# A change to a kernel

A Trainium2 kernel in Tile for eight cores. Each change is traced through the code before it is run; then its result is given, and at the end why.

## The inputs

From the reference program:

~~~python
kernel_name = 'mk_adaln_ffn_d2_seqx_r8_3965dc'
~~~

The reference program's inputs, by name, type and shape, before any split over the cores:

~~~text
x: bfloat16 [8, 128, 128]
cond_8: bfloat16 [8, 8]
L0_cond_W_base: bfloat16 [128, 128]
L0_cond_b_base: bfloat16 [128]
L0_cond_As: bfloat16 [8, 16, 128]
L0_cond_Bs: bfloat16 [8, 128, 16]
L0_ffn_router_w: bfloat16 [8, 128]
L0_ffn_w1: bfloat16 [8, 512, 128]
L0_ffn_b1: bfloat16 [8, 512]
L0_ffn_w2: bfloat16 [8, 128, 512]
L0_ffn_b2: bfloat16 [8, 128]
L1_cond_W_up: bfloat16 [8, 256, 128]
L1_cond_b_up: bfloat16 [8, 256]
L1_cond_W_gate: bfloat16 [8, 256, 128]
L1_cond_b_gate: bfloat16 [8, 256]
L1_cond_W_down: bfloat16 [8, 128, 256]
L1_cond_b_down: bfloat16 [8, 128]
L1_ffn_Wg: bfloat16 [128, 8]
L1_ffn_W1: bfloat16 [8, 128, 512]
L1_ffn_b1: bfloat16 [8, 512]
L1_ffn_W2: bfloat16 [8, 512, 128]
L1_ffn_b2: bfloat16 [8, 128]
~~~

## The kernel

This version passes the check below. Lines that stand in the diff are not repeated here, as marked.

~~~python
import concourse.bass as bass
from concourse import mybir
from concourse.masks import make_identity
A = mybir.ActivationFunctionType
O = mybir.AluOpType
E = mybir.EngineType
BF = mybir.dt.bfloat16
# ... lines 8 to 13 stand in the diff
    nc = tc.nc
    out = outs[0]
    ins = {k: v[tuple(slice(None) for _ in v.shape)] for k, v in ins.items()}
    with tc.sbuf_pool(name="sb", bufs=1) as P, tc.psum_pool(name="ps", bufs=1) as Q:
# ... lines 18 to 24 stand in the diff
        bs_n = sb("bs_n", [128, 8, 16])
        w_er = sb("w_er", [128, 1])
        condr = sb("condr", [1, 8])
        padA = sb("padA", [128, 896])
        rw_n, b1r, b2r, bbase = padA[:, 0:128], padA[:, 128:640], padA[:, 640:768], padA[:, 768:896]
        padB = sb("padB", [128, 2176])
        B1r, B2r, bd_r = padB[:, 0:512], padB[:, 1152:2176], padB[:, 512:640]
        bu_r, bg_r = padB[:, 640:896], padB[:, 896:1152]
        w1n = [sb(f"w1n{e}", [128, 4, 128]) for e in range(8)]
        w2n = [sb(f"w2n{e}", [128, 512]) for e in range(8)]
        wu_n = sb("wu_n", [128, 2, 128])
        wg_n = sb("wg_n", [128, 2, 128])
        wd_n = sb("wd_n", [128, 256])
        wgs = sb("wgs", [128, 8])
        W1 = [sb(f"W1_{q}", [128, 2, 512]) for q in range(4)]
        W2 = [sb(f"W2_{q}", [128, 2, 4, 128]) for q in range(4)]
        idf = sb("idf", [128, 128], F32)
        idb = sb("idb", [128, 128])
        sel = sb("sel", [128, 8, 128])
        ones = sb("ones", [128, 128])
        LT = sb("LT", [128, 128])
        LA = sb("LA", [128, 8, 128])
        wdg = sb("wdg", [128, 2, 128], F32)
        wgd = sb("wgd", [128, 128])
        gbp = sb("gbp", [128, 128])
        warm = sb("warm", [128, 128])
        bsT = sb("bsT", [128, 128])
        weh = sb("weh", [128, 128])
        wel = sb("wel", [128, 128])
        xT = sb("xT", [128, 128])
        xch = sb("xch", [128, 128])
        xcl = sb("xcl", [128, 128])
# ... lines 57 to 65 stand in the diff
        x1h = sb("x1h", [128, 128])
# ... lines 67 to 397 stand in the diff
                cc.wait_inc(recv, 16, acquire=[every[:]])
            nc.sync.dma_start(out=out.rearrange("r (a b) f -> (r a) (b f)", b=8), in_=every[:].rearrange("p r f -> p (r f)"))
~~~

## The check

Each version is built for the chip and then run in the instruction-level simulator with its race detector on. The run must end, and the outputs must be finite and agree with the reference within bounds. A version can fail by a data race, a semaphore race, a deadlock, NaN or inf, wrong values, a read of memory that it has not written, or a refusal by the build. The simulator fills memory that was never written with NaN and refuses most reads of bytes that still belong to an earlier tile. Tile gives a tile its slot at its first write; tiles of one tag take their slots in the order in which the code first writes them, while other ready work may be reordered; a deadlock over slots is found when the kernel is built.

## Change 1, to the kernel above

~~~diff
--- before.py
+++ after.py
@@ -8,6 +8,98 @@
 F32 = mybir.dt.float32
 ALL8 = ("core_a", "core_b", "hbm")
 GROUPS = [list(range(8))]
+LAT = {
+    ("PE", "PE"): 0.0, ("PE", "ACT"): 0.2, ("PE", "DVE"): 0.2, ("ACT", "PE"): 0.19, ("DVE", "PE"): 0.15,
+    ("POOL", "PE"): 0.15, ("DVE", "ACT"): 0.13, ("ACT", "DVE"): 0.15, ("DVE", "DVE"): 0.13, ("ACT", "ACT"): 0.15,
+}
+class Late:
+    def __init__(self, make, root=None, idx=None):
+        self.make, self.root, self.idx, self.tile = make, root, idx, None
+    def __getitem__(self, idx):
+        if Late.emitting:
+            return self.get()[idx]
+        return Late(None, self, idx)
+    def get(self):
+        if self.root is not None:
+            return self.root.get()[self.idx]
+        if self.tile is None:
+            self.tile = self.make()
+        return self.tile
+Late.emitting = False
+def real(x):
+    return x.get() if isinstance(x, Late) else x
+class Plan:
+    def __init__(self):
+        self.ops = []
+    def op(self, eng, dur, fn, r=(), w=(), bank=(), at=0.0, boost=0.0):
+        self.ops.append(dict(eng=eng, dur=dur, fn=fn, r=tuple(r), w=tuple(w), bank=tuple(bank), at=at, boost=boost, deps={}))
+    def order(self):
+        ops = self.ops
+        wr, rd, bk = {}, {}, {}
+        for i, o in enumerate(ops):
+            def dep(j, data):
+                p = ops[j]
+                lat = LAT.get((p["eng"], o["eng"]), 0.15)
+                if not data and p["eng"] == o["eng"]:
+                    lat = 0.0
+                o["deps"][j] = max(o["deps"].get(j, 0.0), lat)
+            for k in o["r"]:
+                for j in wr.get(k, ()):
+                    dep(j, True)
+            for k in o["w"]:
+                for j in wr.get(k, ()):
+                    dep(j, False)
+                for j in rd.get(k, ()):
+                    dep(j, False)
+            for b in o["bank"]:
+                seen = bk.setdefault(b, [])
+                for j in reversed(seen):
+                    dep(j, ops[j]["eng"] != o["eng"])
+                    if ops[j]["eng"] != "PE":
+                        break
+                seen.append(i)
+            for k in o["w"]:
+                wr[k] = [i]
+                rd[k] = []
+            for k in o["r"]:
+                rd.setdefault(k, []).append(i)
+        tail = [0.0] * len(ops)
+        for i in range(len(ops) - 1, -1, -1):
+            o = ops[i]
+            tail[i] += o["dur"]
+            for j, lat in o["deps"].items():
+                tail[j] = max(tail[j], tail[i] + lat)
+        prio = [t + o["boost"] for t, o in zip(tail, ops)]
+        users = [[] for _ in ops]
+        left = [len(o["deps"]) for o in ops]
+        for i, o in enumerate(ops):
+            for j in o["deps"]:
+                users[j].append(i)
+        ready = {i: o["at"] for i, o in enumerate(ops) if not left[i]}
+        free, start, out = {}, [0.0] * len(ops), []
+        est_at = [o["at"] for o in ops]
+        while ready:
+            best = {}
+            for i, t in ready.items():
+                t = max(t, free.get(ops[i]["eng"], 0.0))
+                best.setdefault(ops[i]["eng"], []).append((t, i))
+            picks = []
+            for c in best.values():
+                t0 = min(c)[0]
+                picks.append(min(((-prio[i], t, i) for t, i in c if t <= t0 + 0.05)))
+            _, t, i = min(picks, key=lambda p: (p[1], p[2]))
+            del ready[i]
+            start[i] = t
+            free[ops[i]["eng"]] = t + ops[i]["dur"]
+            out.append(i)
+            for u in users[i]:
+                est_at[u] = max(est_at[u], t + ops[i]["dur"] + ops[u]["deps"][i])
+                left[u] -= 1
+                if not left[u]:
+                    ready[u] = est_at[u]
+        assert len(out) == len(ops)
+        self.start = start
+        return sorted(out, key=lambda i: start[i]), start
 def input_shard_spec():
     return {"x": (ALL8, None, None), "cond_8": (ALL8, None)}
 def kernel(tc, ins, outs):
@@ -18,7 +110,7 @@
         def sb(name, shape, dt=BF):
             return P.tile(shape, dt, name=name)
         def ps(name, shape, bank, dt=F32):
-            return Q.tile(shape, dt, name=name, offset=2048 * bank)
+            return Late(lambda: Q.tile(shape, dt, name=name, offset=2048 * bank))
         x_tc = sb("x_tc", [128, 128])
         wbase = sb("wbase", [128, 128])
         as_n = sb("as_n", [128, 128])
@@ -57,9 +149,10 @@
         rwT = sb("rwT", [128, 8])
         b1c = sb("b1c", [128, 4, 8], F32)
         wT = [sb(f"wT{e}", [128, 8, 128]) for e in range(8)]
-        yv = [sb(f"yv{i}", [128, 128]) for i in range(2)]
-        dg = sb("dg", [128, 8, 128])
-        ye = sb("ye", [128, 8, 128])
+        yv = [sb(f"yv{i}", [128, 128]) for i in range(8)]
+        dg = [sb(f"dg{i}", [128, 128]) for i in range(8)]
+        ye = [sb(f"ye{i}", [128, 4, 128]) for i in range(2)]
+        ids = sb("ids", [128, 8])
         dm = [sb(f"dm{i}", [128, 128]) for i in range(8)]
         g = sb("g", [128, 8], F32)
         gT = sb("gT", [128, 128])
@@ -67,331 +160,342 @@
         x1l = sb("x1l", [128, 128])
         wuT = sb("wuT", [128, 6, 128])
         bdc = sb("bdc", [128, 1])
-        hb = [sb(f"h{i}", [128, 4, 128]) for i in range(3)]
-        hg = [sb(f"hg{i}", [128, 4, 128]) for i in range(6)]
+        hb = [[sb(f"h{i}_{j}", [128, 128]) for j in range(4)] for i in range(3)]
+        hg = [sb(f"hg{i}", [128, 4, 128]) for i in range(8)]
         cmax = sb("cmax", [1, 8], F32)
         cidx = sb("cidx", [1, 8], mybir.dt.uint32)
         lg = sb("lg", [128, 8], F32)
         m8 = sb("m8", [128, 8], F32)
         th = sb("th", [128, 8], F32)
         ee = sb("ee", [128, 8], F32)
-        zz = sb("zz", [128, 4], F32)
-        sil = sb("sil", [128, 2, 128], F32)
-        hid = sb("hid", [128, 2, 128], F32)
-        hidb = sb("hidb", [128, 2, 128])
+        em = sb("em", [128, 8], F32)
+        zz = [sb(f"zz{i}", [128, 1], F32) for i in range(4)]
+        sil = [sb(f"sil{j}", [128, 128], F32) for j in range(2)]
+        hid = [sb(f"hid{j}", [128, 128], F32) for j in range(2)]
+        hidb = [sb(f"hidb{j}", [128, 128]) for j in range(2)]
         xc1 = sb("xc1", [128, 128])
         sc = sb("sc", [128, 8], F32)
         nsc = sb("nsc", [128, 8], F32)
         G = sb("G", [128, 8], F32)
-        cnt = sb("cnt", [128, 8, 2], F32)
-        cn2 = sb("cn2", [128, 8], F32)
-        gm = sb("gm", [128, 8], F32)
+        cnt = [sb(f"cnt{e}", [128, 2], F32) for e in range(8)]
+        gm = [sb(f"gm{e}", [128, 1], F32) for e in range(8)]
         ob = sb("ob", [128, 128])
         every = sb("every", [128, 8, 128])
         jv = [sb(f"jv{i}", [128, 1024]) for i in range(2)]
         ja = [sb(f"ja{i}", [128, 512]) for i in range(2)]
         def dummies(n, bank):
             if n:
-                d = ps("dum", [128, 128], bank)
+                d = Q.tile([128, 128], F32, name="dum", offset=2048 * bank)
                 for _ in range(n):
                     nc.tensor.matmul(d[:], lhsT=warm[:], rhs=warm[:], start=True, stop=True)
+        plan = Plan()
+        Late.emitting = False
+        op = plan.op
+        N1 = 0.062
+        def mm(out, lhsT, rhs, start, stop, r, bank, n=128, w=(), f32=False, at=0.0, boost=0.0):
+            def emit():
+                nc.tensor.matmul(real(out), lhsT=lhsT, rhs=rhs, start=start, stop=stop, skip_group_check=True)
+            op("PE", max(0.03, N1 * n / 128) * (4 if f32 else 1), emit, r=r, w=w, bank=bank, at=at, boost=boost)
+        def tr(out, in_, ident, r, bank, n=128, at=0.0):
+            op("PE", max(0.03, N1 * n / 128), lambda: nc.tensor.transpose(real(out), in_, ident), r=r, bank=bank, at=at)
+        def act(dur, fn, r=(), w=(), bank=(), **k):
+            op("ACT", dur, fn, r=r, w=w, bank=bank, **k)
+        def dve(dur, fn, r=(), w=(), bank=(), **k):
+            op("DVE", dur, fn, r=r, w=w, bank=bank, **k)
+        def pool(dur, fn, r=(), w=(), **k):
+            op("POOL", dur, fn, r=r, w=w, **k)
+        V, S, T, PL = nc.vector, nc.scalar, nc.tensor, nc.gpsimd
         with tc.manual_schedule():
-            nc.vector.memset(warm[:], 0.0)
-            nc.vector.memset(padA[:].bitcast(F32), 0.0)
+            V.memset(warm[:], 0.0)
             make_identity(nc, idf[:])
-            nc.gpsimd.memset(padB[:].bitcast(F32), 0.0)
-            nc.vector.memset(ones[:].bitcast(F32), 0.0)
-            nc.vector.memset(ones[0:1], 1.0)
-            nc.vector.tensor_copy(idb[:], idf[:])
+            V.memset(padA[:].bitcast(F32), 0.0)
+            V.memset(ones[:].bitcast(F32), 0.0)
+            V.memset(ones[0:1], 1.0)
+            V.tensor_copy(idb[:], idf[:])
             nc.sync.dma_start(out=bs_n[:], in_=ins["L0_cond_Bs"].rearrange("e o r -> o e r"))
-            nc.scalar.dma_start(out=w_er[:], in_=ins["cond_8"][0].unsqueeze(1).to_broadcast([8, 16]))
-            nc.sync.dma_start(out=x_tc[:], in_=ins["x"][0])
-            nc.scalar.dma_start(out=as_n[:], in_=ins["L0_cond_As"].rearrange("e r c -> (e r) c"))
-            nc.scalar.dma_start(out=wbase[:], in_=ins["L0_cond_W_base"])
-            nc.scalar.preload_act_table_set("silu_and_others")
-            nc.gpsimd.dma_start(out=bbase[0:1], in_=ins["L0_cond_b_base"].unsqueeze(0))
-            nc.gpsimd.dma_start(out=rw_n[0:8], in_=ins["L0_ffn_router_w"])
-            nc.gpsimd.dma_start(out=b1r[0:8], in_=ins["L0_ffn_b1"])
-            nc.gpsimd.dma_start(out=condr[:], in_=ins["cond_8"])
-            nc.gpsimd.dma_start(out=b2r[0:8], in_=ins["L0_ffn_b2"])
+            S.dma_start(out=x_tc[:], in_=ins["x"][0])
+            S.dma_start(out=wbase[:], in_=ins["L0_cond_W_base"])
+            nc.sync.dma_start(out=as_n[:], in_=ins["L0_cond_As"].rearrange("e r c -> (e r) c"))
+            S.preload_act_table_set("silu_and_others")
+            PL.dma_start(out=w_er[:], in_=ins["cond_8"][0].unsqueeze(1).to_broadcast([8, 16]))
+            PL.dma_start(out=bbase[0:1], in_=ins["L0_cond_b_base"].unsqueeze(0))
+            PL.dma_start(out=rw_n[0:8], in_=ins["L0_ffn_router_w"])
+            PL.dma_start(out=b1r[0:8], in_=ins["L0_ffn_b1"])
+            PL.dma_start(out=condr[:], in_=ins["cond_8"])
+            PL.dma_start(out=b2r[0:8], in_=ins["L0_ffn_b2"])
             for e in range(8):
                 nc.sync.dma_start(out=w1n[e][:], in_=ins["L0_ffn_w1"][e].rearrange("(p j) c -> p j c", j=4))
                 nc.sync.dma_start(out=w2n[e][:], in_=ins["L0_ffn_w2"][e])
-            nc.gpsimd.memset(gbp[:].bitcast(F32), 0.0)
-            nc.gpsimd.memset(LT[:].bitcast(F32), 0.0)
-            nc.gpsimd.memset(LA[64:128].bitcast(F32), 0.0)
-            nc.gpsimd.memset(wdg[:], 0.0)
-            nc.gpsimd.memset(wgd[:].bitcast(F32), 0.0)
-            nc.gpsimd.memset(sel[:].bitcast(F32), 0.0)
-            nc.gpsimd.dma_start(out=wgs[:], in_=ins["L1_ffn_Wg"])
-            nc.gpsimd.dma_start(out=B1r[0:8], in_=ins["L1_ffn_b1"])
-            nc.gpsimd.dma_start(out=B2r[0:1], in_=ins["L1_ffn_b2"].rearrange("e h -> (e h)").unsqueeze(0))
-            nc.gpsimd.tensor_copy(sel[0:8], idf[0:8, 0:8].unsqueeze(2).to_broadcast([8, 8, 128]))
-            nc.gpsimd.tensor_copy(sel[32:40], idf[32:40, 32:40].unsqueeze(2).to_broadcast([8, 8, 128]))
-            nc.gpsimd.tensor_copy(wgd[:, 0:8], wgs[:])
-            nc.gpsimd.tensor_copy(wgd[:, 32:40], wgs[:])
-            dummies(34, 6)
-            pt = ps("pt", [128, 1024], 0, BF)
-            nc.tensor.transpose(pt[:, 0:128], bs_n[:].rearrange("o e r -> o (e r)"), idb[:])
-            nc.vector.tensor_scalar(bsT[:], pt[:, 0:128], w_er[:, 0:1], 2.0, O.mult, O.mult)
-            nc.tensor.transpose(pt[:, 128:256], x_tc[:], idb[:])
-            nc.vector.tensor_copy(xT[:], pt[:, 128:256])
+            PL.memset(padB[:].bitcast(F32), 0.0)
+            PL.dma_start(out=wgs[:], in_=ins["L1_ffn_Wg"])
+            PL.dma_start(out=B1r[0:8], in_=ins["L1_ffn_b1"])
+            PL.dma_start(out=B2r[0:1], in_=ins["L1_ffn_b2"].rearrange("e h -> (e h)").unsqueeze(0))
+            PL.memset(gbp[:].bitcast(F32), 0.0)
+            dummies(26, 6)
+            t_w = [4.0 + 0.8 * e for e in range(8)]
+            pool(0.1, lambda: PL.memset(LT[:].bitcast(F32), 0.0), w=["LT"], at=6.5)
+            pool(0.45, lambda: PL.memset(LA[64:128].bitcast(F32), 0.0), w=["LAz"])
+            pool(0.24, lambda: PL.memset(wdg[:], 0.0), w=["wdg"])
+            pool(0.1, lambda: PL.memset(wgd[:].bitcast(F32), 0.0), w=["wgd"])
+            pool(0.1, lambda: PL.tensor_tensor(ids[:], idb[:, 0:8], idb[:, 32:40], O.add), w=["ids"])
+            pool(0.98, lambda: PL.tensor_copy(sel[:], ids[:].unsqueeze(2).to_broadcast([128, 8, 128])), r=["ids"], w=["sel"])
+            pool(0.13, lambda: PL.tensor_copy(wgd[:, 0:8], wgs[:]), w=["wgd"])
+            pool(0.13, lambda: PL.tensor_copy(wgd[:, 32:40], wgs[:]), w=["wgd"])
+            pt = ps("pt", [128, 256], 6, BF)
+            pt2 = ps("pt2", [128, 128], 7, BF)
+            tr(pt[:, 0:128], bs_n[:].rearrange("o e r -> o (e r)"), idb[:], (), [6], at=2.7)
+            dve(0.19, lambda: V.tensor_scalar(bsT[:], pt[:, 0:128], w_er[:, 0:1], 2.0, O.mult, O.mult), w=["bsT"], bank=[6], at=2.9)
+            tr(pt2[:], x_tc[:], idb[:], (), [7], at=2.8)
+            dve(0.13, lambda: V.tensor_copy(xT[:], pt2[:]), w=["xT"], bank=[7])
             pw = ps("pw", [128, 128], 6)
-            nc.tensor.matmul(pw[:], lhsT=wbase[:], rhs=idb[:], start=True, stop=False)
-            nc.tensor.matmul(pw[:], lhsT=as_n[:], rhs=bsT[:], start=False, stop=True)
-            nc.scalar.activation(weh[:], pw[:], A.Copy)
-            pr = ps("pr", [128, 40], 4, BF)
-            nc.tensor.transpose(pr[:, 0:8], rw_n, idb[:, 0:8])
+            mm(pw[:], wbase[:], idb[:], True, False, (), [6], at=3.6)
+            mm(pw[:], as_n[:], bsT[:], False, True, ["bsT"], [6], at=3.2)
+            act(0.16, lambda: S.activation(weh[:], pw[:], A.Copy), w=["weh"], bank=[6])
+            dve(0.2, lambda: V.tensor_tensor(wel[:], pw[:], weh[:], O.subtract), r=["weh"], w=["wel"], bank=[6])
+            px = ps("px", [128, 128], 7)
+            mm(px[:], bbase, ones[:], True, False, (), [7], at=3.6)
+            mm(px[:], weh[:], xT[:], False, True, ["weh", "xT"], [7])
+            act(0.16, lambda: S.activation(xch[:], px[:], A.Copy), w=["xch"], bank=[7])
+            mm(px[:], wel[:], xT[:], False, True, ["wel", "xT"], [7])
+            dve(0.2, lambda: V.tensor_tensor(xcl[:], px[:], xch[:], O.subtract), r=["xch"], w=["xcl"], bank=[7])
+            pr = ps("pr", [128, 40], 6, BF)
+            tr(pr[:, 0:8], rw_n, idb[:, 0:8], (), [6], n=8, at=4.5)
             for j in range(4):
-                nc.tensor.transpose(pr[:, 8 + 8 * j:16 + 8 * j], b1r[:, j::4], idb[:, 0:8])
-            px = ps("px", [128, 128], 7)
-            nc.tensor.matmul(px[:], lhsT=bbase, rhs=ones[:], start=True, stop=False)
-            nc.tensor.matmul(px[:], lhsT=weh[:], rhs=xT[:], start=False, stop=True)
-            nc.vector.tensor_tensor(wel[:], pw[:], weh[:], O.subtract)
-            nc.scalar.activation(xch[:], px[:], A.Copy)
-            nc.vector.tensor_copy(b1c[:], pr[:, 8:40].rearrange("p (j e) -> p j e", j=4))
-            nc.vector.tensor_copy(rwT[:], pr[:, 0:8])
-            def transp(e, split=False):
-                t = ps(f"t{e}", [128, 8, 128], e % 2, BF)
-                for j in range(4):
-                    nc.tensor.transpose(t[:, j], w1n[e][:, j], idb[:])
-                if split:
-                    nc.vector.tensor_copy(wT[e][:, 0:4], t[:, 0:4])
-                for j in range(4):
-                    nc.tensor.transpose(t[:, 4 + j], w2n[e][:, j::4], idb[:])
-                if split:
-                    nc.vector.tensor_copy(wT[e][:, 4:8], t[:, 4:8])
+                tr(pr[:, 8 + 8 * j:16 + 8 * j], b1r[:, j::4], idb[:, 0:8], (), [6], n=8, at=5.0)
+            dve(0.1, lambda: V.tensor_copy(b1c[:], pr[:, 8:40].rearrange("p (j e) -> p j e", j=4)), w=["b1c"], bank=[6])
+            dve(0.07, lambda: V.tensor_copy(rwT[:], pr[:, 0:8]), w=["rwT"], bank=[6])
+            def transp(e):
+                if e == 0:
+                    ta, tb = ps("t0a", [128, 4, 128], 0, BF), ps("t0b", [128, 4, 128], 1, BF)
+                    ba, bb = 0, 1
                 else:
-                    nc.vector.tensor_copy(wT[e][:], t[:])
-            def up(e, dve=()):
-                u = ps(f"u{e}", [128, 4, 128], 2 + e % 2)
-                h = hb[e % 3]
-                for j in range(4):
-                    nc.tensor.matmul(u[:, j], lhsT=wT[e][:, j], rhs=xch[:], start=True, stop=True)
-                for j in range(4):
-                    if j in dve:
-                        nc.vector.tensor_scalar(h[:, j], u[:, j], b1c[:, j, e:e + 1], 0.0, O.add, O.max)
+                    t = ps(f"t{e}", [128, 8, 128], e % 2, BF)
+                    ta, tb, ba, bb = t[:, 0:4], t[:, 4:8], e % 2, e % 2
+                for j in range(4):
+                    tr(ta[:, j], w1n[e][:, j], idb[:], (), [ba], at=t_w[e])
+                if e == 0:
+                    dve(0.33, lambda: V.tensor_copy(wT[e][:, 0:4], ta[:]), w=["w1T0"], bank=[ba])
+                for j in range(4):
+                    tr(tb[:, j], w2n[e][:, j::4], idb[:], (), [bb], at=t_w[e] + 0.4)
+                if e == 0:
+                    dve(0.33, lambda: V.tensor_copy(wT[e][:, 4:8], tb[:]), w=["w2T0"], bank=[bb])
+                else:
+                    dve(0.6, lambda: V.tensor_copy(wT[e][:], t[:]), w=[f"w1T{e}", f"w2T{e}"], bank=[ba])
+            def up(e):
+                if e == 7:
+                    ua, ub = ps("u7a", [128, 2, 128], 3), ps("u7b", [128, 2, 128], 2)
+                    uj = [ua[:, 0], ua[:, 1], ub[:, 0], ub[:, 1]]
+                    bj = [3, 3, 2, 2]
+                else:
+                    u = ps(f"u{e}", [128, 4, 128], 2 + e % 2)
+                    uj = [u[:, j] for j in range(4)]
+                    bj = [2 + e % 2] * 4
+                for j in range(4):
+                    mm(uj[j], wT[e][:, j], xch[:], True, True, [f"w1T{e}", "xch"], [bj[j]])
+                for j in range(4):
+                    h = hb[e % 3][j]
+                    if (e == 7 and j >= 2) or e in DVE_RELU:
+                        dve(0.26, lambda h=h, j=j: V.tensor_scalar(h[:], real(uj[j]), b1c[:, j, e:e + 1], 0.0, O.add, O.max), r=["b1c"], w=[f"h{e % 3}.{j}"], bank=[bj[j]])
                     else:
-                        nc.scalar.activation(h[:, j], u[:, j], A.Relu, bias=b1c[:, j, e:e + 1])
-            y4 = ps("y4", [128, 4, 128], 4)
+                        act(0.25, lambda h=h, j=j: S.activation(h[:], real(uj[j]), A.Relu, bias=b1c[:, j, e:e + 1]), r=["b1c"], w=[f"h{e % 3}.{j}"], bank=[bj[j]])
             def down(e):
-                y = y4[:, e % 4]
-                h = hb[e % 3]
-                for j in range(4):
-                    nc.tensor.matmul(y, lhsT=h[:, j], rhs=wT[e][:, 4 + j], start=(j == 0), stop=(j == 3))
-                nc.vector.tensor_copy(yv[e % 2][:], y)
+                b = 4 if e % 2 == 0 else 6
+                y = ps(f"y{e}", [128, 128], b)
+                for j in range(4):
+                    mm(y[:], hb[e % 3][j][:], wT[e][:, 4 + j], j == 0, j == 3, [f"w2T{e}", f"h{e % 3}.{j}"], [b])
+                dve(0.2, lambda: V.tensor_copy(yv[e][:], y[:]), w=[f"yv{e}"], bank=[b])
+            DVE_RELU = (5,)
+            pl = ps("pl", [128, 8], 7)
+            mm(pl[:], xch[:], rwT[:], True, False, ["xch", "rwT"], [7], n=8)
+            mm(pl[:], xcl[:], rwT[:], False, True, ["xcl", "rwT"], [7], n=8)
+            dve(0.07, lambda: V.tensor_copy(lg[:], pl[:]), w=["lg"], bank=[7])
+            dve(0.08, lambda: V.max(m8[:], lg[:]), r=["lg"], w=["m8"])
+            dve(0.13, lambda: V.tensor_scalar(ee[:], lg[:], m8[:, 0:1], None, O.subtract), r=["lg", "m8"], w=["ee"])
+            act(0.1, lambda: S.activation(th[:], ee[:], A.Tanh, scale=0.5), r=["ee"], w=["th"])
+            dve(0.07, lambda: V.tensor_scalar(ee[:], th[:], -1.0, 1.0, O.mult, O.add), r=["th"], w=["ee"])
+            dve(0.12, lambda: V.reciprocal(ee[:], ee[:]), r=["ee"], w=["ee"])
+            dve(0.08, lambda: V.scalar_tensor_tensor(ee[:], th[:], 1.0, ee[:], O.add, O.mult, accum_out=zz[0][:]), r=["th", "ee"], w=["ee", "z0"])
+            dve(0.14, lambda: V.scalar_tensor_tensor(em[:], lg[:], m8[:, 1:2], ee[:], O.is_ge, O.mult, accum_out=zz[1][:]), r=["lg", "ee"], w=["em", "z1"])
+            dve(0.07, lambda: V.scalar_tensor_tensor(zz[2][:], zz[0][:], 1e-9, zz[1][:], O.mult, O.add), r=["z0", "z1"], w=["z2"])
+            dve(0.08, lambda: V.reciprocal(zz[3][:], zz[2][:]), r=["z2"], w=["z3"])
+            dve(0.13, lambda: V.tensor_scalar(g[:], em[:], zz[3][:, 0:1], None, O.mult), r=["em", "z3"], w=["g"])
+            pool(0.13, lambda: PL.tensor_copy(gbp[:, 0:8], g[:]), r=["g"], w=["gbp"])
+            for e in range(8):
+                pool(0.34, lambda e=e: PL.tensor_scalar(dg[e][:], idb[:], g[:, e:e + 1], 1.0, O.mult, O.mult), r=["g"], w=[f"dg{e}"])
+            dve(0.08, lambda: V.max(cmax[:], condr[:]), w=["cmax"], at=5.5)
+            dve(0.08, lambda: V.max_index(cidx[:], cmax[:], condr[:]), r=["cmax"], w=["cidx"])
+            def late_loads():
+                ei = nc.sync.value_load(cidx[0:1, 0:1], min_val=0, max_val=7)
+                nc.sync.dma_start(out=wu_n[:], in_=ins["L1_cond_W_up"][bass.ds(ei, 1)].rearrange("a (p j) d -> p (a j) d", j=2))
+                nc.sync.dma_start(out=wg_n[:], in_=ins["L1_cond_W_gate"][bass.ds(ei, 1)].rearrange("a (p j) d -> p (a j) d", j=2))
+                nc.sync.dma_start(out=wd_n[:], in_=ins["L1_cond_W_down"][bass.ds(ei, 1)].rearrange("a d h -> d (a h)"))
+                for q in range(4):
+                    nc.sync.dma_start(out=W1[q][:], in_=ins["L1_ffn_W1"][2 * q:2 * q + 2].rearrange("e h f -> h e f"))
+                    nc.sync.dma_start(out=W2[q][:], in_=ins["L1_ffn_W2"][2 * q:2 * q + 2].rearrange("e (p j) h -> p e j h", j=4))
+            op("SP", 2.5, late_loads, r=["cidx"], w=["wcond"])
+            def late_biases():
+                ep = PL.value_load(cidx[0:1, 0:1], min_val=0, max_val=7)
+                PL.dma_start(out=bu_r[0:1], in_=ins["L1_cond_b_up"][bass.ds(ep, 1)])
+                PL.dma_start(out=bg_r[0:1], in_=ins["L1_cond_b_gate"][bass.ds(ep, 1)])
+                PL.dma_start(out=bd_r[0:1], in_=ins["L1_cond_b_down"][bass.ds(ep, 1)])
+            pool(1.6, late_biases, r=["cidx"], w=["bcond"])
             pa = ps("pa", [128, 128], 5)
+            mm(pa[:], x_tc[:], idb[:], True, False, (), [5], at=3.0)
             def comb(e):
-                nc.tensor.matmul(pa[:], lhsT=yv[e % 2][:], rhs=dg[:, e], start=False, stop=(e == 7))
-            transp(0, split=True)
-            nc.tensor.matmul(px[:], lhsT=wel[:], rhs=xT[:], start=False, stop=True, skip_group_check=True)
-            nc.vector.tensor_tensor(xcl[:], px[:], xch[:], O.subtract)
+                mm(pa[:], yv[e][:], dg[e][:], False, e == 7, [f"yv{e}", f"dg{e}"], [5])
+            transp(0)
+            transp(1)
             up(0)
-            transp(1)
-            pl = ps("pl", [128, 8], 6)
-            nc.tensor.matmul(pl[:], lhsT=xch[:], rhs=rwT[:], start=True, stop=False)
-            nc.tensor.matmul(pl[:], lhsT=xcl[:], rhs=rwT[:], start=False, stop=True)
-            nc.vector.tensor_copy(lg[:], pl[:])
-            nc.vector.max(m8[:], lg[:])
-            nc.vector.max(cmax[:], condr[:])
-            nc.vector.tensor_scalar(ee[:], lg[:], m8[:, 0:1], None, O.subtract)
-            nc.vector.max_index(cidx[:], cmax[:], condr[:])
-            nc.scalar.activation(th[:], ee[:], A.Tanh, scale=0.5)
-            nc.tensor.matmul(pa[:], lhsT=x_tc[:], rhs=idb[:], start=True, stop=False)
             transp(2)
             up(1)
-            nc.vector.tensor_scalar(ee[:], th[:], -1.0, 1.0, O.mult, O.add)
-            nc.vector.reciprocal(ee[:], ee[:])
-            nc.vector.scalar_tensor_tensor(ee[:], th[:], 1.0, ee[:], O.add, O.mult, accum_out=zz[:, 0:1])
-            nc.vector.scalar_tensor_tensor(ee[:], lg[:], m8[:, 1:2], ee[:], O.is_ge, O.mult, accum_out=zz[:, 1:2])
-            nc.vector.scalar_tensor_tensor(zz[:, 2:3], zz[:, 0:1], 1e-9, zz[:, 1:2], O.mult, O.add)
-            nc.vector.reciprocal(zz[:, 3:4], zz[:, 2:3])
-            nc.vector.tensor_scalar(g[:], ee[:], zz[:, 3:4], None, O.mult)
-            nc.gpsimd.tensor_copy(gbp[:, 0:8], g[:])
-            for e in range(8):
-                nc.gpsimd.tensor_scalar(dg[:, e], idb[:], g[:, e:e + 1], 1.0, O.mult, O.mult)
-            ei = nc.sync.value_load(cidx[0:1, 0:1], min_val=0, max_val=7)
-            nc.sync.dma_start(out=wu_n[:], in_=ins["L1_cond_W_up"][bass.ds(ei, 1)].rearrange("a (p j) d -> p (a j) d", j=2))
-            nc.sync.dma_start(out=wg_n[:], in_=ins["L1_cond_W_gate"][bass.ds(ei, 1)].rearrange("a (p j) d -> p (a j) d", j=2))
-            nc.sync.dma_start(out=wd_n[:], in_=ins["L1_cond_W_down"][bass.ds(ei, 1)].rearrange("a d h -> d (a h)"))
-            ep = nc.gpsimd.value_load(cidx[0:1, 0:1], min_val=0, max_val=7)
-            nc.gpsimd.dma_start(out=bu_r[0:1], in_=ins["L1_cond_b_up"][bass.ds(ep, 1)])
-            nc.gpsimd.dma_start(out=bg_r[0:1], in_=ins["L1_cond_b_gate"][bass.ds(ep, 1)])
-            nc.gpsimd.dma_start(out=bd_r[0:1], in_=ins["L1_cond_b_down"][bass.ds(ep, 1)])
-            for q in range(4):
-                nc.sync.dma_start(out=W1[q][:], in_=ins["L1_ffn_W1"][2 * q:2 * q + 2].rearrange("e h f -> h e f"))
-                nc.sync.dma_start(out=W2[q][:], in_=ins["L1_ffn_W2"][2 * q:2 * q + 2].rearrange("e (p j) h -> p e j h", j=4))
-            transp(3)
-            down(0)
-            up(2)
-            pg = ps("pg", [128, 128], 6, BF)
-            nc.tensor.transpose(pg[:], gbp[:], idb[:])
-            nc.vector.tensor_copy(gT[:], pg[:])
-            transp(4)
-            down(1)
-            comb(0)
-            for e in range(3, 8):
-                up(e, dve={3: (), 4: (3,), 5: (3,), 6: (3,), 7: (2, 3)}[e])
-                if e == 3:
-                    nc.tensor.matmul(pa[:], lhsT=b2r, rhs=gT[:], start=False, stop=False)
-                if e + 2 < 8:
-                    transp(e + 2)
-                if e == 6:
-                    t = ps("tc1", [128, 6, 128], 0, BF)
-                    for j in range(2):
-                        nc.tensor.transpose(t[:, j], wu_n[:, j], idb[:])
-                        nc.tensor.transpose(t[:, 2 + j], wg_n[:, j], idb[:])
-                        nc.tensor.transpose(t[:, 4 + j], wd_n[:, j::2], idb[:])
-                    nc.vector.tensor_copy(wuT[:], t[:])
-                if e == 7:
-                    pd = ps("pd", [128, 3, 8], 6)
-                    for j in range(2):
-                        nc.tensor.matmul(pd[:, j], lhsT=wd_n[:, j::2], rhs=wgs[:], start=True, stop=True)
-                    nc.tensor.matmul(pd[:, 2, 0:1], lhsT=bd_r, rhs=ones[:, 0:1], start=True, stop=True)
-                down(e - 1)
+            for e in range(2, 8):
+                if e + 1 < 8:
+                    transp(e + 1)
+                down(e - 2)
+                up(e)
+                if e == 4:
+                    pg = ps("pg", [128, 128], 7, BF)
+                    tr(pg[:], gbp[:], idb[:], ["gbp"], [7])
+                    dve(0.13, lambda: V.tensor_copy(gT[:], pg[:]), w=["gT"], bank=[7])
+                    mm(pa[:], b2r, gT[:], False, False, ["gT"], [5])
                 comb(e - 2)
-            pug = ps("pug", [128, 4, 128], 7)
-            for j in range(2):
-                nc.tensor.matmul(pug[:, j], lhsT=bu_r[:, j::2], rhs=ones[:], start=(j == 0), stop=False, skip_group_check=True)
-                nc.tensor.matmul(pug[:, 2 + j], lhsT=bg_r[:, j::2], rhs=ones[:], start=False, stop=False, skip_group_check=True)
+            t = ps("tc1", [128, 6, 128], 0, BF)
+            for j in range(2):
+                tr(t[:, j], wu_n[:, j], idb[:], ["wcond"], [0], at=11.8)
+                tr(t[:, 2 + j], wg_n[:, j], idb[:], ["wcond"], [0], at=12.2)
+                tr(t[:, 4 + j], wd_n[:, j::2], idb[:], ["wcond"], [0], at=12.6)
+            dve(0.47, lambda: V.tensor_copy(wuT[:], t[:]), w=["wuT"], bank=[0])
+            pd = ps("pd", [128, 3, 8], 7)
+            for j in range(2):
+                mm(pd[:, j], wd_n[:, j::2], wgs[:], True, True, ["wcond"], [7], n=8, at=12.6)
+            mm(pd[:, 2, 0:1], bd_r, ones[:, 0:1], True, True, ["bcond"], [7], n=1, at=12.6)
+            dve(0.08, lambda: V.tensor_copy(wdg[:, :, 0:8], pd[:, 0:2]), w=["wdg"], bank=[7])
+            dve(0.08, lambda: V.tensor_copy(wdg[:, :, 32:40], pd[:, 0:2]), w=["wdg"], bank=[7])
+            dve(0.07, lambda: V.tensor_copy(bdc[:], pd[:, 2, 0:1]), w=["bdc"], bank=[7])
+            down(6)
+            down(7)
             comb(6)
-            down(7)
-            nc.vector.tensor_copy(wdg[:, :, 0:8], pd[:, 0:2])
-            nc.vector.tensor_copy(wdg[:, :, 32:40], pd[:, 0:2])
-            nc.vector.tensor_copy(bdc[:], pd[:, 2, 0:1])
+            comb(7)
             us = {}
             def bias1(e):
-                u = us[e] = ps(f"v{e}", [128, 4, 128], (0, 1, 2, 3, 6, 7, 6, 7)[e])
-                for j in range(4):
-                    nc.tensor.matmul(u[:, j], lhsT=B1r[:, j::4], rhs=sel[:, e], start=(j == 0), stop=False, skip_group_check=True)
-            def up1(e):
-                u = us[e]
-                w = W1[e // 2][:, e % 2]
-                for j in range(4):
-                    nc.tensor.matmul(u[:, j], lhsT=w[:, j::4], rhs=xc1[:], start=False, stop=True, skip_group_check=True)
-                nc.scalar.activation(hg[e % 6][:], u[:], A.Gelu)
-            bias1(0)
-            bias1(1)
-            comb(7)
-            nc.scalar.activation(x1h[:], pa[:], A.Copy)
-            nc.vector.tensor_tensor(x1l[:], pa[:], x1h[:], O.subtract)
-            bias1(2)
-            dummies(2, 6)
-            for src, last in ((x1h, False), (x1l, True)):
-                for j in range(4):
-                    nc.tensor.matmul(pug[:, j], lhsT=wuT[:, j], rhs=src[:], start=False, stop=last, skip_group_check=True)
-            for j in range(2):
-                nc.scalar.activation(sil[:, j], pug[:, j], A.Silu)
-                nc.vector.tensor_tensor(hid[:, j], sil[:, j], pug[:, 2 + j], O.mult)
-            nc.vector.tensor_copy(hidb[:], hid[:])
-            nc.scalar.preload_act_table_set("gelu_and_others")
-            pSc = ps("pSc", [128, 2, 128], 6)
-            pS, pc = pSc[:, 0], pSc[:, 1]
-            nc.tensor.matmul(pS, lhsT=wgd[:], rhs=bdc[:, 0:1].to_broadcast([128, 128]), start=True, stop=False, skip_group_check=True)
-            nc.tensor.matmul(pc, lhsT=bd_r, rhs=ones[:], start=False, stop=False, skip_group_check=True)
-            bias1(3)
-            for j in range(2):
-                nc.tensor.matmul(pS, lhsT=wdg[:, j], rhs=hid[:, j], start=False, stop=(j == 1), skip_group_check=True)
-            for j in range(2):
-                nc.tensor.matmul(pc, lhsT=wuT[:, 4 + j], rhs=hidb[:, j], start=False, stop=(j == 1), skip_group_check=True)
-            nc.vector.tensor_copy(LT[0:40], pS[0:40])
-            nc.vector.tensor_tensor(LT[32:40], pS[32:40], LT[32:40], O.subtract)
-            with tc.collective(replica_groups=GROUPS, shared_outs=[LA[0:64]], sems=1) as cc:
-                (recv,) = cc.sems
-                cc.remote_dma_broadcast_einops(LA[0:64], LT[0:64], remote_sem=recv, repeat="R p f -> S p R f")
-                cc.wait_inc(recv, 16, acquire=[LA[0:64]])
-            nc.scalar.activation(xc1[:], pc, A.Copy)
+                b = (0, 1, 2, 3, 4, 5, 6, 7)[e]
+                u = us[e] = (ps(f"v{e}", [128, 4, 128], b), b)
+                for j in range(4):
+                    mm(u[0][:, j], B1r[:, j::4], sel[:, e], j == 0, False, ["sel"], [b], at=9.0)
+            pu = ps("pu", [128, 2, 128], 7)
+            pgt = ps("pgt", [128, 2, 128], 4)
+            for j in range(2):
+                mm(pu[:, j], bu_r[:, j::2], ones[:], j == 0, False, ["bcond"], [7])
+                mm(pgt[:, j], bg_r[:, j::2], ones[:], j == 0, False, ["bcond"], [4])
+            for e in range(4):
+                bias1(e)
+            act(0.16, lambda: S.activation(x1h[:], pa[:], A.Copy), w=["x1h"], bank=[5])
+            dve(0.2, lambda: V.tensor_tensor(x1l[:], pa[:], x1h[:], O.subtract), r=["x1h"], w=["x1l"], bank=[5])
+            for j in range(2):
+                for src, last in (("x1h", False), ("x1l", True)):
+                    sv = x1h if src == "x1h" else x1l
+                    mm(pu[:, j], wuT[:, j], sv[:], False, last, ["wuT", src], [7])
+            for j in range(2):
+                for src, last in (("x1h", False), ("x1l", True)):
+                    sv = x1h if src == "x1h" else x1l
+                    mm(pgt[:, j], wuT[:, 2 + j], sv[:], False, last, ["wuT", src], [4])
+            for j in range(2):
+                act(0.16, lambda j=j: S.activation(sil[j][:], pu[:, j], A.Silu), w=[f"sil{j}", "silu"], bank=[7])
+                dve(0.2, lambda j=j: V.tensor_tensor(hid[j][:], sil[j][:], pgt[:, j], O.mult), r=[f"sil{j}"], w=[f"hid{j}"], bank=[4])
+            act(1.28, lambda: S.preload_act_table_set("gelu_and_others"), r=["silu"], w=["gelu"])
+            for j in range(2):
+                dve(0.13, lambda j=j: V.tensor_copy(hidb[j][:], hid[j][:]), r=[f"hid{j}"], w=[f"hidb{j}"])
+            pS = ps("pS", [128, 128], 6)
+            mm(pS[:], wgd[:], bdc[:, 0:1].to_broadcast([128, 128]), True, False, ["wgd", "bdc"], [6])
+            pc = ps("pc", [128, 128], 5)
+            mm(pc[:], bd_r, ones[:], True, False, ["bcond"], [5])
+            for j in range(2):
+                mm(pS[:], wdg[:, j], hid[j][:], False, j == 1, ["wdg", f"hid{j}"], [6], f32=True)
+            for j in range(2):
+                mm(pc[:], wuT[:, 4 + j], hidb[j][:], False, j == 1, ["wuT", f"hidb{j}"], [5])
+            dve(0.2, lambda: V.tensor_copy(LT[0:40], pS[0:40]), w=["LT"], bank=[6])
+            dve(0.2, lambda: V.tensor_tensor(LT[32:40], pS[32:40], LT[32:40], O.subtract), r=["LT"], w=["LT"], bank=[6])
+            def gather():
+                with tc.collective(replica_groups=GROUPS, shared_outs=[LA[0:64]], sems=1) as cc:
+                    (recv,) = cc.sems
+                    cc.remote_dma_broadcast_einops(LA[0:64], LT[0:64], remote_sem=recv, repeat="R p f -> S p R f")
+                    cc.wait_inc(recv, 16, acquire=[LA[0:64]])
+            pool(1.1, gather, r=["LT", "LAz"], w=["LA"])
+            act(0.16, lambda: S.activation(xc1[:], pc[:], A.Copy), r=["gelu"], w=["xc1"], bank=[5])
             yb = [ps(f"yb{i}", [128, 4, 128], 4 + i) for i in range(2)]
             for i in range(2):
-                nc.tensor.matmul(yb[i][:], lhsT=ones[:], rhs=B2r[:, 512 * i:512 * i + 512], start=True, stop=False, skip_group_check=True)
-            for e in range(4):
-                up1(e)
-            po = ps("po", [128, 8], 7)
-            nc.tensor.matmul(po[:], lhsT=LT[:], rhs=sel[:, :, 0], start=True, stop=True)
-            nc.vector.tensor_copy(sc[:], po[:])
-            nc.vector.tensor_scalar(nsc[:], po[:], -1.0, None, O.mult)
-            nc.scalar.activation(G[:], sc[:], A.Tanh, scale=0.5)
-            nc.vector.tensor_scalar(G[:], G[:], 0.5, 0.5, O.mult, O.add)
+                mm(yb[i][:], ones[:], B2r[:, 512 * i:512 * i + 512], True, False, (), [4 + i], n=512)
+            def up1(e):
+                u, b = us[e]
+                w = W1[e // 2][:, e % 2]
+                for j in range(4):
+                    mm(u[:, j], w[:, j::4], xc1[:], False, True, ["xc1"], [b])
+                act(0.48, lambda: S.activation(hg[e][:], u[:], A.Gelu), r=["gelu"], w=[f"hg{e}"], bank=[b])
             def down1(e):
                 y = yb[e // 4][:, e % 4]
                 w = W2[e // 2][:, e % 2]
                 for j in range(4):
-                    nc.tensor.matmul(y, lhsT=hg[e % 6][:, j], rhs=w[:, j], start=False, stop=(j == 3), skip_group_check=True)
-            def yevac(i):
-                nc.vector.tensor_copy(ye[:, 4 * i:4 * i + 4], yb[i][:])
-            def fill(e, bank, k):
-                r = ps(f"r{e}_{k}", [128, 512], bank + k)
-                nc.tensor.matmul(r[:], lhsT=sel[:, e], rhs=LA[:, 4 * k:4 * k + 4].rearrange("p r t -> p (r t)"), start=True, stop=True)
-                return r
-            def rank_v(e, bank):
-                r = ps(f"r{e}", [128, 1024], bank)
+                    mm(y, hg[e][:, j], w[:, j], False, j == 3, [f"hg{e}"], [4 + e // 4])
+                if e % 4 == 3:
+                    i = e // 4
+                    dve(0.6, lambda: V.tensor_copy(ye[i][:], yb[i][:]), w=[f"ye{i}"], bank=[4 + i])
+            po = ps("po", [128, 8], 7)
+            mm(po[:], LT[:], sel[:, :, 0], True, True, ["LT", "sel"], [7], n=8)
+            dve(0.07, lambda: V.tensor_copy(sc[:], po[:]), w=["sc"], bank=[7])
+            dve(0.07, lambda: V.tensor_scalar(nsc[:], po[:], -1.0, None, O.mult), w=["nsc"], bank=[7])
+            act(0.1, lambda: S.activation(G[:], sc[:], A.Tanh, scale=0.5), r=["sc", "gelu"], w=["G0"])
+            pool(0.1, lambda: PL.tensor_scalar(G[:], G[:], 0.5, 0.5, O.mult, O.add), r=["G0"], w=["G"])
+            def lrow(k):
+                return LA[:, 4 * k:4 * k + 4].rearrange("p r t -> p (r t)")
+            def rank_v(e, b):
+                r = ps(f"r{e}", [128, 1024], b)
                 for k in range(2):
-                    nc.tensor.matmul(r[:, 512 * k:512 * k + 512], lhsT=sel[:, e], rhs=LA[:, 4 * k:4 * k + 4].rearrange("p r t -> p (r t)"), start=True, stop=True)
-                nc.vector.tensor_scalar(jv[e % 2][:], r[:], sc[:, e:e + 1], 0.0, O.is_gt, O.add, accum_out=cnt[:, e, 0:1])
-                nc.vector.scalar_tensor_tensor(gm[:, e:e + 1], cnt[:, e, 0:1], 255.5, G[:, e:e + 1], O.is_lt, O.mult)
-            def rank_a(e, bank):
+                    mm(r[:, 512 * k:512 * k + 512], sel[:, e], lrow(k), True, True, ["LA", "sel"], [b, b + 1], n=512)
+                dve(1.19, lambda: V.tensor_scalar(jv[e % 2][:], r[:], sc[:, e:e + 1], 0.0, O.is_gt, O.add, accum_out=cnt[e][:, 0:1]), r=["sc"], w=[f"cnt{e}", f"jv{e % 2}"], bank=[b, b + 1])
+                pool(0.12, lambda: PL.tensor_scalar(gm[e][:], cnt[e][:, 0:1], 255.5, G[:, e:e + 1], O.is_lt, O.mult), r=[f"cnt{e}", "G"], w=[f"gm{e}"])
+                pool(0.34, lambda: PL.tensor_scalar(dm[e][:], idb[:], gm[e][:, 0:1], 1.0, O.mult, O.mult), r=[f"gm{e}"], w=[f"dm{e}"])
+            def rank_a(e, b):
                 for k in range(2):
-                    r = ps(f"r{e}_{k}", [128, 512], bank + k)
-                    nc.tensor.matmul(r[:], lhsT=sel[:, e], rhs=LA[:, 4 * k:4 * k + 4].rearrange("p r t -> p (r t)"), start=True, stop=True)
-                    nc.scalar.activation(ja[k][:], r[:], A.Sign, bias=nsc[:, e:e + 1], accum_out=cnt[:, e, k:k + 1])
-            def mask_a(e):
-                nc.vector.tensor_tensor(cn2[:, e:e + 1], cnt[:, e, 0:1], cnt[:, e, 1:2], O.add)
-                nc.vector.scalar_tensor_tensor(gm[:, e:e + 1], cn2[:, e:e + 1], -512.0, G[:, e:e + 1], O.is_lt, O.mult)
-            def diag(e, eng):
-                eng.tensor_scalar(dm[e][:], idb[:], gm[:, e:e + 1], 1.0, O.mult, O.mult)
-            pf = [None]
-            def comb1(e, first=False, last=False):
-                if first:
-                    pf[0] = ps("pf", [128, 128], 4)
-                    nc.tensor.matmul(pf[0][:], lhsT=x1h[:], rhs=idb[:], start=True, stop=False)
-                    nc.tensor.matmul(pf[0][:], lhsT=x1l[:], rhs=idb[:], start=False, stop=False)
-                nc.tensor.matmul(pf[0][:], lhsT=dm[e][:], rhs=ye[:, e], start=False, stop=last)
-            down1(0)
-            down1(1)
-            bias1(4)
-            up1(4)
+                    r = ps(f"r{e}_{k}", [128, 512], b + k)
+                    mm(r[:], sel[:, e], lrow(k), True, True, ["LA", "sel"], [b + k], n=512)
+                    act(0.665, lambda k=k, r=r: S.activation(ja[k][:], r[:], A.Sign, bias=nsc[:, e:e + 1], accum_out=cnt[e][:, k:k + 1]), r=["nsc", "gelu"], w=[f"cnt{e}.{k}", f"ja{k}"], bank=[b + k])
+                pool(0.12, lambda: PL.tensor_tensor(cnt[e][:, 0:1], cnt[e][:, 0:1], cnt[e][:, 1:2], O.add), r=[f"cnt{e}.0", f"cnt{e}.1"], w=[f"cnt{e}"])
+                pool(0.12, lambda: PL.tensor_scalar(gm[e][:], cnt[e][:, 0:1], -512.0, G[:, e:e + 1], O.is_lt, O.mult), r=[f"cnt{e}", "G"], w=[f"gm{e}"])
+                pool(0.34, lambda: PL.tensor_scalar(dm[e][:], idb[:], gm[e][:, 0:1], 1.0, O.mult, O.mult), r=[f"gm{e}"], w=[f"dm{e}"])
+            def bias_up(e, b):
+                u = ps(f"v{e}", [128, 4, 128], b)
+                us[e] = (u, b)
+                for j in range(4):
+                    mm(u[:, j], B1r[:, j::4], sel[:, e], j == 0, False, ["sel"], [b])
+                up1(e)
+            for e in range(4):
+                up1(e)
+            bias_up(4, 6)
+            bias_up(5, 7)
+            for e in range(4):
+                down1(e)
             rank_v(0, 0)
-            down1(2)
-            bias1(5)
-            up1(5)
-            down1(3)
+            bias_up(6, 6)
             rank_v(1, 2)
-            yevac(0)
-            diag(0, nc.gpsimd)
-            bias1(6)
-            up1(6)
-            down1(4)
+            bias_up(7, 7)
             rank_v(2, 0)
-            diag(1, nc.gpsimd)
-            bias1(7)
-            up1(7)
-            down1(5)
-            down1(6)
+            for e in range(4, 8):
+                down1(e)
             rank_a(5, 6)
-            down1(7)
             rank_v(3, 2)
-            yevac(1)
-            diag(2, nc.gpsimd)
             rank_a(6, 6)
             rank_v(4, 0)
-            diag(3, nc.gpsimd)
-            comb1(0, first=True)
-            comb1(1)
-            comb1(2)
             rank_a(7, 6)
-            mask_a(5)
-            mask_a(6)
-            diag(5, nc.gpsimd)
-            diag(6, nc.gpsimd)
-            diag(4, nc.vector)
-            comb1(3)
-            comb1(5)
-            comb1(6)
-            comb1(4)
-            mask_a(7)
-            diag(7, nc.vector)
-            comb1(7, last=True)
-            nc.vector.tensor_copy(ob[:], pf[0][:])
+            pf = ps("pf", [128, 128], 4)
+            mm(pf[:], x1h[:], idb[:], True, False, ["x1h"], [4])
+            mm(pf[:], x1l[:], idb[:], False, False, ["x1l"], [4])
+            for e in (0, 1, 2, 5, 3, 6, 4, 7):
+                mm(pf[:], dm[e][:], ye[e // 4][:, e % 4], False, e == 7, [f"dm{e}", f"ye{e // 4}"], [4])
+            dve(0.2, lambda: V.tensor_copy(ob[:], pf[:]), w=["ob"], bank=[4])
+            order, start = plan.order()
+            Late.emitting = True
+            for i in order:
+                plan.ops[i]["fn"]()
             with tc.collective(replica_groups=GROUPS, shared_outs=[every[:]], sems=1) as cc:
                 (recv,) = cc.sems
                 cc.remote_dma_broadcast_einops(every[:].rearrange("p r f -> p (r f)"), ob[:], remote_sem=recv, repeat="R (a b) f -> S (R a) (b f)", sizes=dict(a=16, b=8))
~~~

### Trace

1. The diff, in order.
 - Hunk 1: adds `LAT`, `Late` (deferred PSUM tile), `Plan` (list scheduler over declared `r`, `w`, `bank`).
 - Hunk 2: `ps` returns a `Late`.
 - Hunk 3: `yv` 2→8 tiles, `dg` and `ye` split, new `ids`.
 - Hunk 4: `hb` split per j, `hg` 6→8, `em` new, `zz`, `sil`, `hid`, `hidb`, `cnt`, `gm` split, `cn2` gone. The body becomes planned ops, then `for i in order: plan.ops[i]["fn"]()`. Banks 0 to 7 are reassigned, `sel` is rebuilt, and some DMAs and masks move engine.

2. Does `Late` resolve in every use? While planning, `ta[:, j]` with `ta = t[:, 0:4]` gives a `Late` whose root is a `Late`. `get` recurses to `t.get()[:, 0:4][:, j]`, and `mm`, `tr` and `up` wrap with `real`. Lambdas such as `V.tensor_copy(yv[e][:], y[:])` index only after `Late.emitting = True`, so they get a real AP. `dummies` runs earlier and calls `Q.tile` directly. Resolved.

3. Do closures capture the right loop values? `dg` uses `e=e`; `sil`, `hid`, `hidb` use `j=j`; `rank_a` uses `k=k, r=r`. `transp`, `up`, `down`, `down1` take `e` as parameter, and `i` in `down1` is local. Kernel-level `t` (tc1) is not rebound later, since `transp` has its own `t`. `DVE_RELU` is set before `up(0)`. No stale capture.

4. Can emission put a consumer before its producer? `order` sorts by `start`. A dependent starts at least `t + dur + lat` later, with every `dur` above zero and `lat` at least zero, so every declared edge survives the sort.

5. Does the bank rule keep a bank in plan order? For each bank the loop walks `reversed(seen)`, adds each PE op, and stops after including the first non-PE op. Example, bank 7: px's first matmul depends on the `xT` copy; the second depends on the first and on that copy; the `xch` activation depends on the second. The third PE op then depends on the activation. Thus each bank is a total chain in plan order.

6. Tiles per bank in plan order.
 - Bank 0: t0a, t2, t4, t6, tc1, v0, r0, r2, r4.
 - Bank 1: t0b, t1, t3, t5, t7, v1, then the second halves of r0, r2, r4, declared `[b, b + 1]`.
 - Bank 2: u0, u2, u4, u6, u7b, v2, r1, r3. Bank 3: u1, u3, u5, u7a, v3, then r1, r3 halves.
 - Bank 4: y0, y2, y4, y6, pgt, yb0, pf. Bank 5: pa, pc, yb1.
 - Bank 6: dum, pt, pw, pr, y1, y3, y5, y7, pS, v4, v6, r5_0, r6_0, r7_0.
 - Bank 7: pt2, px, pl, pg, pd, pu, po, v5, v7, r5_1, r6_1, r7_1.
 Is an old tile touched after its successor? `wel` reads pw before pr in the plan; px's third matmul and `xcl` come before pl; `ye0` is copied before pf; `xc1` is copied before yb1. None is.

7. Accumulation bits. The Trainium skill's PSUM page says that `first_mm` clears the bits of the whole bank, and that a later matmul without it overwrites where clear. `pu` and `pgt` set start only at j==0, so j==1's first write overwrites and later ones add. `bias1` does likewise. px and pS each have their bank alone while open. `pd` has three complete groups that never add. pf ends with e==7 last in `(0,1,2,5,3,6,4,7)`. The sums are right.

8. Undeclared reads. W1 is read by `up1` with `r=["xc1"]` only, while its DMA sits in `late_loads`. xc1 comes from pc, which reads wuT, which comes from tc1 with `wcond`: so `late_loads` precedes transitively, and W2 follows through hg. `em` omits `m8`, but `ee` already depended on it. `b2r`, `wgs`, `B1r`, `B2r`, `as_n`, `w_er` are DMAs issued before the plan. LA's upper half carries `LAz`, and the gather reads that key. The hg copies are eight separate tiles. Every read has an earlier writer in program order.

9. Reused buffers. `hb[e % 3][j]`: up(3) writes `h0.j` and depends on down(0)'s readers, registered in `rd`; down(0) is planned in trip e=2, before up(3) in trip e=3. Last trip: up(7) writes `h1.j` after down(4), planned in trip e=6. `jv` and `ja` have write keys. `ee` is rewritten only after `th` reads it. All ordered, and Tile derives semaphores from the emitted order.

10. Is `sel` the same matrix? `ids` = idb[:, 0:8] + idb[:, 32:40], so row e and row 32+e have 1 in column e, the rest 0. The copy fills all 128 partitions, so no memset is missing. The two old partial copies gave this too.

11. GPSIMD operands. The new Pool ops use idb, g, G, cnt, gm, dg, dm, ids, sel: all SBUF, hence legal against the skill's rule that GpSimd cannot touch PSUM. `(cnt < 255.5) * G` equals the former mask; for rank_a the two columns are summed in place, then compared with -512.0, as `cn2` was. Is `is_lt` with a pointer second scalar accepted on Pool? The Trainium skill does not say; nothing printed speaks against it.

12. Activation tables. `th` precedes the Silus through g, comb, x1h; the preload reads "silu", whose last writer is the second Silu, ordered after the first by w-w. Gelu, G's Tanh and Sign read "gelu". Relu lies upstream. Order holds.

13. Hang? `value_load` on SP and Pool waits for cidx, itself fed by condr's DMA issued before the plan. Waits point only to earlier emitted instructions, and every core emits one deterministic order, so the gather is met by all. The gather on Pool precedes its readers through "LA". No cycle.

14. Space. yv grows 1.5 KiB and hg 2 KiB; the total stays well below the limit. Each new PSUM tile fits one bank, and r{e} declares both of its banks.

15. Weighing: the riskiest access is the reordered use of banks by differently shaped tiles, closed by the walk over `reversed(seen)` together with creation at emission. The remaining doubt is whether the builder takes the new Pool forms. No fault was found; the forecast is a pass.

Verdict before the run: it passes the check (chance of passing: 80 in 100).

### Result

The version passed the check.

## Why change 1 passed

A near version was refused by the build:

~~~text
ValueError: I-795: Engine Pool is invalid for TensorScalarPtr instruction. Must be DVE. A scalar_tensor_tensor runs only on the Vector engine (DVE), and the compiler refuses the program. Use nc.vector.scalar_tensor_tensor
~~~

From that version to this one (the hunks that bear on the fault; 5 others are left out):

~~~diff
--- before.py
+++ after.py
@@ -436,5 +453,5 @@
                     mm(r[:, 512 * k:512 * k + 512], sel[:, e], lrow(k), True, True, ["LA", "sel"], [b, b + 1], n=512)
                 dve(1.19, lambda: V.tensor_scalar(jv[e % 2][:], r[:], sc[:, e:e + 1], 0.0, O.is_gt, O.add, accum_out=cnt[e][:, 0:1]), r=["sc"], w=[f"cnt{e}", f"jv{e % 2}"], bank=[b, b + 1])
-                pool(0.12, lambda: PL.scalar_tensor_tensor(gm[e][:], cnt[e][:, 0:1], 255.5, G[:, e:e + 1], O.is_lt, O.mult), r=[f"cnt{e}", "G"], w=[f"gm{e}"])
+                pool(0.12, lambda: PL.tensor_scalar(gm[e][:], cnt[e][:, 0:1], 255.5, G[:, e:e + 1], O.is_lt, O.mult), r=[f"cnt{e}", "G"], w=[f"gm{e}"])
                 pool(0.34, lambda: PL.tensor_scalar(dm[e][:], idb[:], gm[e][:, 0:1], 1.0, O.mult, O.mult), r=[f"gm{e}"], w=[f"dm{e}"])
             def rank_a(e, b):
@@ -444,5 +461,5 @@
                     act(0.665, lambda k=k, r=r: S.activation(ja[k][:], r[:], A.Sign, bias=nsc[:, e:e + 1], accum_out=cnt[e][:, k:k + 1]), r=["nsc", "gelu"], w=[f"cnt{e}.{k}", f"ja{k}"], bank=[b + k])
                 pool(0.12, lambda: PL.tensor_tensor(cnt[e][:, 0:1], cnt[e][:, 0:1], cnt[e][:, 1:2], O.add), r=[f"cnt{e}.0", f"cnt{e}.1"], w=[f"cnt{e}"])
-                pool(0.12, lambda: PL.scalar_tensor_tensor(gm[e][:], cnt[e][:, 0:1], -512.0, G[:, e:e + 1], O.is_lt, O.mult), r=[f"cnt{e}", "G"], w=[f"gm{e}"])
+                pool(0.12, lambda: PL.tensor_scalar(gm[e][:], cnt[e][:, 0:1], -512.0, G[:, e:e + 1], O.is_lt, O.mult), r=[f"cnt{e}", "G"], w=[f"gm{e}"])
                 pool(0.34, lambda: PL.tensor_scalar(dm[e][:], idb[:], gm[e][:, 0:1], 1.0, O.mult, O.mult), r=[f"gm{e}"], w=[f"dm{e}"])
             def bias_up(e, b):
~~~

The place where the near version broke is the expert mask, which this change moves to GPSIMD. The near version wrote it as `PL.scalar_tensor_tensor(gm[e][:], cnt[e][:, 0:1], 255.5, G[:, e:e + 1], O.is_lt, O.mult)`, and in `rank_a` with `-512.0`. The build answered "Engine Pool is invalid for TensorScalarPtr instruction. Must be DVE" and named `scalar_tensor_tensor`. That rule comes from the message. The message names no line. Those two calls are the only Pool ones of that kind in the printed hunks, and by the message's rule each of them is refused: `rank_v` emits it for experts 0 to 4, `rank_a` for 5 to 7.

The passing version writes `PL.tensor_scalar(gm[e][:], cnt[e][:, 0:1], 255.5, G[:, e:e + 1], O.is_lt, O.mult)`. The `G` column becomes a second per-partition scalar instead of a second tensor. The output is one column per partition, so the value is still the comparison times `G`, and the thresholds are unchanged. The remaining `scalar_tensor_tensor` calls, on `ee`, `em` and `zz[2]`, are issued on `V`, the engine that the message asks for. All operands of the mask are SBUF tiles, which meets the skill's rule that GpSimd cannot touch PSUM.

On a chip. No chip run of this version is shown, and a pass in the simulator leaves that open.

The trace in hindsight. The forecast was right. Step 11 reached the deciding lines: it checked that the mask operands lie in SBUF and that the arithmetic equals the former mask. Its question about `is_lt` with a pointer second scalar on Pool was left on "nothing printed speaks against it", so the point that the build accepts this form rested on a guess. The result settles it for the build: the form is accepted. Steps 5 to 9, on bank order, accumulation and undeclared reads, agree with the pass. The trace named no fault, and the run found none.

To carry over. When an elementwise op moves from the Vector engine to GPSIMD, check the instruction form as well as the operand memory: here `scalar_tensor_tensor` was refused on Pool, while `tensor_scalar` with a column as its second scalar was accepted.
